# A change to a kernel

A Trainium2 kernel in raw Bass. Each change is traced through the code before it is run; then its result is given, and at the end why.

## The inputs

From the reference program:

~~~python
kernel_name = 'mk_flamingo_gated_d1_seqx_r4_4e4fe0'
~~~

The reference program's inputs, by name, type and shape:

~~~text
x: float32 [2, 1024, 256]
ctx_768: float32 [2, 64, 192]
g_xattn: float32 [1]
g_ffn: float32 [1]
L0_xattn_g_x: float32 [256]
L0_xattn_b_x: float32 [256]
L0_xattn_g_c: float32 [192]
L0_xattn_b_c: float32 [192]
L0_xattn_Wq: float32 [256, 1024]
L0_xattn_Wk: float32 [192, 1024]
L0_xattn_Wv: float32 [192, 1024]
L0_xattn_Wo: float32 [1024, 256]
L0_ffn_router_w: float32 [256, 8]
L0_ffn_router_b: float32 [8]
L0_ffn_w1: float32 [8, 256, 512]
L0_ffn_b1: float32 [8, 512]
L0_ffn_w2: float32 [8, 512, 256]
L0_ffn_b2: float32 [8, 256]
L0_ffn_sw1: float32 [2, 256, 512]
L0_ffn_sb1: float32 [2, 512]
L0_ffn_sw2: float32 [2, 512, 256]
L0_ffn_sb2: float32 [2, 256]
~~~

## The kernel

This version passes the check below. Parts that the changes do not touch are left out, as marked.

~~~python
import numpy as np
import concourse.bass as bass
from concourse import mybir
from contextlib import ExitStack
F32 = mybir.dt.float32
F32R = mybir.dt.float32r
I32 = mybir.dt.int32
U32 = mybir.dt.uint32
ALU = mybir.AluOpType
ACT = mybir.ActivationFunctionType
AX = mybir.AxisListType
P = 128
BATCH, SEQ, D = 2, 1024, 256
TOK = BATCH * SEQ
NT = TOK // P
TPB = SEQ // P
KD = D // P
H, DH, CTX, CDIM = 16, 64, 64, 192
NPAIR = H // 2
HJ = H * CTX
KC, CK = 2, CDIM // 2
E, S, HID = 8, 2, 512
# ... lines 23 to 32 left out
TPS = SUB // P
# ... lines 34 to 36 left out
BANK = 512
INNER = H * DH
# ... lines 39 to 45 stand in the diff
GROUP_OUT = 4
NAME_TILES = (E - 1) * NT + SLOT_TILES
NAME = 3
IN_FLIGHT = 4
BACK = 4
# ... lines 51 to 53 left out
def build(nc, x, ctx, g_xattn, g_ffn, g_x, b_x, g_c, b_c, Wq, Wk, Wv, Wo,
          router_w, router_b, w1, b1, w2, b2, sw1, sb1, sw2, sb2, out):
    st = ExitStack()
    with st:
        def sb(name, shape, dt=F32):
            return st.enter_context(nc.sbuf_tensor(name, shape, dt))
        def sem(name):
            return st.enter_context(nc.semaphore(name))
        psum = st.enter_context(nc.psum_tensor("psum", [P, 8 * BANK], F32))
        bank = [psum[:, i * BANK:(i + 1) * BANK] for i in range(8)]
# ... lines 64 to 67 left out
        HT_WORDS, W_WORDS, SW_WORDS = SHC * SUB, E * HC * D, S * KD * HID
        AT_X = 0
        AT_COLS = AT_X + NT * D
        AT_Y = AT_COLS + 2 * KD * SUB
        AT_YT = AT_Y + 2 * KC * INNER
        AT_W = AT_YT + KD * TOK
        AT_SW = AT_W + 2 * W_WORDS
# ... lines 75 to 86 left out
        xs_all = at_words("xs_all", [P, NT, D], AT_X)
# ... lines 88 to 90 left out
        A_WORDS = BATCH * KD * HJ
        A = split("A", [P, BATCH, KD, HJ], AT_W, AT_W + A_WORDS)
        VW = split("VW", [P, BATCH, NPAIR, D], AT_W + 2 * A_WORDS, AT_W + 3 * A_WORDS)
        w1_raw = at_words("w1_raw", [P, E, KD, HID], AT_W)
        w1_s = split("w1", [P, E, KD, HID], AT_W + W_WORDS, AT_W)
# ... lines 96 to 103 left out
        wv_sb = at_words("wv_sb", [P, KC, INNER], AT_Y + KC * INNER)
        wq_sb = at_words("wq_sb", [P, KD, INNER], AT_YT)
        wo_sb = at_words("wo_sb", [P, NPAIR, D], AT_YT + KD * INNER)
        b2_split = at_words("b2_split", [COPIES * GAP, D], AT_Y, F32R)
        def row_of(word, specs):
            got = []
            for name, shape, dt in specs:
                got.append(at_words(name, shape, word, dt))
# ... lines 112 to 120 stand in the diff
            ("zbuf", [P, 2, D], F32), ("xn_raw", [P, 2, KD, P], F32), ("xn_hi", [P, 2, KD, P], F32R),
            ("xn_lo", [P, 2, KD, P], F32R), ("pt_hi", [P, NPAIR, P], F32R), ("pt_lo", [P, NPAIR, P], F32R),
            ("ybuf", [P, 2, D], F32), ("yTb", [P, 2, KD, P], F32), ("vbd", [P, NPAIR, BATCH, P], F32)])
# ... lines 124 to 126 left out
        (vec_rows, cvec_rows, b2_rows, st1, ones, before, iota_e_i, iota_tile_i, iota_slot_i,
         iota_e, iota_tile, iota_slot, oh, chosen, run_a0, run_a1, run_b0, run_b1, run_e0, run_e1, full_tile, tiles_e,  tot, place, picked, pos_f, passed,
         emap_f, first_row, unused, two_u, ends_s, moved, moved_f, val, idx, prob, dif, ex, den, mv1, ve1, ra, rq, rb, r1, mx, sm, rinv, lg, v8, i8), end = row_of(scratch, [
# ... lines 130 to 148 left out
        assert AT_W2 <= scratch and end <= END, (scratch, end, END)
# ... lines 150 to 157 left out
        late = shared_buffers("late", AT_W + W_WORDS, AT_W + W_WORDS + 2 * KD * SUB)
        final = shared_buffers("final", AT_W + W_WORDS + SUB_WORDS, AT_W2)
        y_got = [at_words(f"y_got{i}", [P, NT, D], AT_W + i * NT * D) for i in range(2)]
        assert 2 * NT * D <= W_WORDS and SUB_WORDS + 2 * KD * SUB <= W_WORDS
        assert 4 * SUB + 2 * HT_WORDS <= W_WORDS
        (hs, hr, xsl, xsT_hi, xsT_lo, ysl, hr_hi, hr_lo, xsT2_lo), end = row_of(AT_STEP, [
            ("hs", [P, HID], F32), ("hr", [P, HC, P], F32), ("xsl", [P, 2, D], F32),
            ("xsT_hi", [P, KD, P], F32R), ("xsT_lo", [P, KD, P], F32R), ("ysl", [P, 2, D], F32),
            ("hr_hi", [P, 2, HC, P], F32R), ("hr_lo", [P, 2, HC, P], F32R), ("xsT2_lo", [P, KD, 2 * P], F32R)])
# ... lines 167 to 177 left out
        assert end <= AT_W2
# ... lines 179 to 204 left out
        bias_w = sb("bias_w", [P, 2, SUB], F32R)
        ld_ctx, ld_cvec, ld_v, ld_o, ld_small, ld_gate, ld_b2, rows_moved = (
# ... lines 207 to 215 stand in the diff
                             "b2_ready"))
        cmv_ready, cve_ready, crc_ready, cn_ready, cnt_psum, cnt_ready = (
            sem(n) for n in ("cmv_ready", "cve_ready", "crc_ready", "cn_ready", "cnt_psum", "cnt_ready"))
        kv_zeroed, cvec_psum, cvec_ready, vec_psum, vec_ready, kv_psum, kv_ready, wqt_psum, wqt_ready = (
            sem(n) for n in ("kv_zeroed", "cvec_psum", "cvec_ready", "vec_psum", "vec_ready", "kv_psum", "kv_ready",
                             "wqt_psum", "wqt_ready"))
        wqt_act = sem("wqt_act")
        fold_psum, fold_hi, fold_lo, vw_psum, vw_hi, vw_lo = (
            sem(n) for n in ("fold_psum", "fold_hi", "fold_lo", "vw_psum", "vw_hi", "vw_lo"))
        st1_ready, mv1_ready, r1_step, r1_ready, tg_ready, htg_ready = (
            sem(n) for n in ("st1_ready", "mv1_ready", "r1_step", "r1_ready", "tg_ready", "htg_ready"))
        z_ready, zt_psum, xn_raw_ready, xn_hi_ready, xn_ready, s_psum, max_ready, sub_ready, exp_ready = (
            sem(n) for n in ("z_ready", "zt_psum", "xn_raw_ready", "xn_hi_ready", "xn_ready", "s_psum", "max_ready",
                             "sub_ready", "exp_ready"))
        half_ready, sum_ready, rcp_ready, p_ready, pt_psum, pt_hi_ready, pt_lo_ready, o_psum = (
            sem(n) for n in ("half_ready", "sum_ready", "rcp_ready", "p_ready", "pt_psum", "pt_hi_ready", "pt_lo_ready",
                             "o_psum"))
        x1_ready, st2_ready, mv2_ready, ve2_ready, r2_ready, y_ready = (
            sem(n) for n in ("x1_ready", "st2_ready", "mv2_ready", "ve2_ready", "r2_ready", "y_ready"))
        y_kept = [sem(f"y_kept{i}") for i in range(2)]
        yt_psum, yt_ready, l_psum, l_ready, val_ready, idx_ready, top_kept = (
            sem(n) for n in ("yt_psum", "yt_ready", "l_psum", "l_ready", "val_ready", "idx_ready", "top_kept"))
        sw_hi_ready, sw_ready, w1_hi_ready, w1_ready, w2_hi_ready, w2_ready = (
            sem(n) for n in ("sw_hi_ready", "sw_ready", "w1_hi_ready", "w1_ready", "w2_hi_ready", "w2_ready"))
        tables_ready, rank_read, runs_ready = sem("tables_ready"), sem("rank_read"), sem("runs_ready")
        route, chosen_ready, count_psum, dif_ready, ex_ready, pos_ready, routed_all = (
            sem(n) for n in ("route", "chosen_ready", "count_psum", "dif_ready", "ex_ready", "pos_ready", "routed_all"))
        first_pair_used = sem("first_pair_used")
        cols_hi, cols_ready, comb_step, cur_ready, sh_psum, sh_raw, sh_hi, sh_lo, acc_psum, acc_free = (
            sem(n) for n in ("cols_hi", "cols_ready", "comb_step", "cur_ready", "sh_psum", "sh_raw",
                             "sh_hi", "sh_lo", "acc_psum", "acc_free"))
        names_ready, weights_kept, scattered = sem("names_ready"), sem("weights_kept"), sem("scattered")
        pair_summed, summed = sem("pair_summed"), sem("summed")
        table_loaded = [sem(f"table_loaded{i}") for i in range(IN_FLIGHT)]
        got = [sem(f"got{i}") for i in range(NT // GROUP_OUT)]
        xsl_loaded = [sem(f"xsl_loaded{i}") for i in range(2)]
        xsl2_loaded = [sem(f"xsl2_loaded{i}") for i in range(2)]
        half_used, sw_moved = (sem(n) for n in ("half_used", "sw_moved"))
        w1_moved = sem("w1_moved")
        xt_psum, xt_hi, xt_lo, b1_ready, h_psum, h_ready, ht_psum, ht_raw, ht_hi, ht_lo, ye_psum, ye_ready = (
            sem(n) for n in ("xt_psum", "xt_hi", "xt_lo", "b1_ready", "h_psum", "h_ready", "ht_psum", "ht_raw", "ht_hi",
                             "ht_lo", "ye_psum", "ye_ready"))
        y_stored = [sem(f"y_stored{i}") for i in range(2)]
        bias_psum = sem("bias_psum")
        out_ready, out_stored = sem("out_ready"), sem("out_stored")
        x_rows = x.rearrange("b (t p) d -> p (b t) d", p=P)
# ... lines 262 to 270 left out
        STEPS = range(-LEAD, NT + 3)
        LOOP0, LOOP1 = LEAD, NT - LEAD
# ... lines 273 to 287 stand in the diff
                    before[i]()
                step(i, i % 2, lambda t: 0 <= t < NT, i)
            with eng.Fori(0, (LOOP1 - LOOP0) // TOGETHER) as j:
                for u in range(TOGETHER):
                    step(LOOP0 + u + j * TOGETHER, u % 2, lambda t: True, None, u == 0)
            for i in range(LOOP1, STEPS.stop):
                if i in before:
                    before[i]()
                step(i, i % 2, lambda t: 0 <= t < NT, i)
        SW_PIECES = LOOP1 - LOOP0
        SW_PIECE = 2 * SW_WORDS // SW_PIECES
# ... lines 299 to 324 left out
        def routed(eng, step, double, before={}):
            for s in range(DOUBLE0):
                if s in before:
                    before[s]()
                step(s, s % 2)
# ... lines 330 to 335 left out
            for s in range(SINGLE1, SLOT_TILES):
                step(s, s % 2)
# ... lines 338 to 342 left out
        def group(g):
            return slice(g * GROUP_OUT, (g + 1) * GROUP_OUT)
# ... lines 345 to 347 left out
        def _(sp):
            sp.dma_start(ctx_sb[:, :], ctx.rearrange("b j c -> (b j) c")).then_inc(ld_ctx, 16)
            sp.dma_start(cvec_rows[KC:2 * KC, :], b_c.rearrange("(k p) -> k p", p=CK)).then_inc(ld_cvec, 16)
# ... lines 351 to 364 stand in the diff
            sp.dma_start(sw_raw[:, SW_WORDS:].rearrange("p (m n) -> p m n", m=SHC),
                         sw2.rearrange("s (m p) n -> p (s m) n", p=P)).then_inc(ld_sw, 16)
# ... lines 367 to 387 left out
            for t in range(NT - 4):
                keep_y(t)
                if t == LEAD:
# ... lines 391 to 403 left out
            for s in range(SLOT_TILES):
# ... lines 405 to 412 left out
                if n >= 0:
                    for i in range(2):
# ... lines 415 to 418 left out
                        piece = slice((2 * n + i) * SW_WORDS // BACK, (2 * n + i + 1) * SW_WORDS // BACK)
                        sp.dma_start(sw_s[1][:, piece].bitcast(F32), sw_lo_kept[:, piece]).then_inc(sw_moved, 16)
# ... lines 421 to 426 left out
            def store_late(c):
                for t in range(c * TPS, (c + 1) * TPS):
                    sp.wait_ge(out_ready, t - EARLY * TPS + 1)
                    sp.dma_start(out_rows[:, t, :], xs_all[:, t, :]).then_inc(out_stored, 16)
            for n, g in enumerate(GROUPS_OUT[1:]):
                sp.wait_ge(summed, n + 2)
                sp.dma_start(out_rows[:, group(g), :], xs_all[:, group(g), :]).then_inc(out_stored, 16)
# ... lines 434 to 438 left out
        def _(pool):
# ... lines 440 to 442 left out
            pool.wait_ge(consts_a, 3)
            nc.gpsimd.affine_select(out=ident[:, :], in_=ones[:, :], compare_op=ALU.is_equal, fill=0.0, base=0,
# ... lines 445 to 451 stand in the diff
            nc.gpsimd.tensor_tensor(rc[:, :], vec[:, :], minus_half[:, 0:1], ALU.pow).then_inc(crc_ready, 1)
            nc.gpsimd.iota(iota_e_i[:, :], [[1, E]], base=0, channel_multiplier=0).then_inc(counters, 1)
# ... lines 454 to 467 left out
            def twice_first(n_group):
                first, end = GROUPS[n_group]
                g, n = slice(first, end), n_group * 6
                pool.wait_ge(mv1_ready, end)
                nc.gpsimd.tensor_scalar(ve1[:, g], mv1[:, g, 1], EPS, None, ALU.add).then_inc(r1_step, 1)
                pool.wait_ge(r1_step, n + 1)
                nc.gpsimd.tensor_tensor(ra[:, g], ve1[:, g], minus_half[:, g], ALU.pow).then_inc(r1_step, 1)
                pool.wait_ge(r1_step, n + 2)
                nc.gpsimd.tensor_tensor(rq[:, g], ra[:, g], ra[:, g], ALU.mult).then_inc(r1_step, 1)
            def twice_last(n_group):
                first, end = GROUPS[n_group]
                g, n = slice(first, end), n_group * 6
                pool.wait_ge(r1_step, n + 3)
                nc.gpsimd.tensor_tensor(rq[:, g], rq[:, g], mv1[:, g, 1], ALU.mult).then_inc(r1_step, 1)
                pool.wait_ge(r1_step, n + 4)
                nc.gpsimd.tensor_scalar(rq[:, g], rq[:, g], EPS, None, ALU.add).then_inc(r1_step, 1)
                pool.wait_ge(r1_step, n + 5)
                nc.gpsimd.tensor_tensor(rb[:, g], rq[:, g], minus_half[:, g], ALU.pow).then_inc(r1_step, 1)
                pool.wait_ge(r1_step, n + 6)
                nc.gpsimd.tensor_tensor(r1[:, g], ra[:, g], rb[:, g], ALU.mult).then_inc(r1_ready, 1)
            def twice(n_group):
                twice_first(n_group)
                twice_last(n_group)
            def beside_last():
# ... lines 492 to 497 stand in the diff
                    if has(i - 1):
# ... lines 499 to 503 left out
                def halves():
                    if has(i + 1):
# ... lines 506 to 508 left out
                        nc.gpsimd.tensor_tensor(half_sum[:, :, :], Eb[q][:, :, 0:CTX // 2], Eb[q][:, :, CTX // 2:], ALU.add
# ... lines 510 to 516 left out
                def normalise():
                    if has(i + 1):
                        pool.wait_ge(rcp_ready, i + 2)
                        for g in range(2):
                            heads = slice(g * H // 2, (g + 1) * H // 2)
                            nc.gpsimd.tensor_tensor(Eb[q][:, heads, :], Eb[q][:, heads, :],
                                                    rinv[:, q, heads].unsqueeze(2).broadcast_to([P, H // 2, CTX]), ALU.mult
                                                    ).then_inc(p_ready, 1)
                def split_columns():
                    if has(i + 3):
                        pool.wait_ge(xn_hi_ready, i + 4)
                        nc.gpsimd.tensor_tensor(xn_lo[:, q, :, :], xn_raw[:, q, :, :], xn_hi[:, q, :, :].bitcast(F32),
                                                ALU.subtract).then_inc(xn_ready, 1)
                if fixed == 0:
                    split_columns()
                    normalise()
                else:
# ... lines 534 to 542 stand in the diff
                    nc.gpsimd.tensor_tensor(sw_s[1][:, piece], sw_raw[:, piece], sw_s[0][:, piece].bitcast(F32),
                                            ALU.subtract).then_inc(sw_ready, 1)
            cols_h, cols_l = early[0]
            def columns_rest(c):
                pool.wait_ge(cols_hi, c + 1)
                nc.gpsimd.tensor_tensor(cols_l[:, :, :, :], yT[:, c * TPS:(c + 1) * TPS, :, :],
                                        cols_h[:, :, :, :].bitcast(F32), ALU.subtract).then_inc(cols_ready, 1)
            turns = [(n, k, t) for n in range(len(RANKED)) for k in range(TOPK) for t in range(NT)[RANKED[n]]]
            def name(first, end):
                for n, k, t in turns[first:end]:
                    pool.wait_ge(pos_ready, n * TOPK + k + 1)
                    if (n, k, t) == turns[0]:
                        pool.wait_ge(names_filled, 16)
                        pool.wait_ge(names_ready, 2 * TOPK)
# ... lines 557 to 563 stand in the diff
                name(n, n + NAMED_PACE)
            def gather(s):
# ... lines 566 to 623 left out
        def _(act):
# ... lines 625 to 633 left out
            nc.scalar.activation(cvec_col[:, :], bank[CVEC_BANK][0:CK, 0:NCVEC], ACT.Copy).then_inc(cvec_ready, 1)
            act.wait_ge(cvec_ready, 1)
            act.wait_ge(cnt_psum, 1)
            nc.scalar.activation(cnT[0:CK, 0, :], bank[CN_BANKS[0]][0:CK, 0:P], ACT.Identity,
                                 bias=bc_col[:, 0:1], scale=gc_col[:, 0:1]).then_inc(cnt_ready, 1)
            def blocks(dst, n, src, scale):
                act.wait_ge(kv_psum, n + 1)
                g = n % 2
                src = src[:, :].rearrange("p (c b j) -> p c b j", c=NPAIR // 2, b=BATCH)
                for a in range(2):
# ... lines 644 to 652 stand in the diff
                                     bank[WQ_BANK + n].rearrange("p (c k n) -> p c k n", c=2, k=KD), ACT.Copy
                                     ).then_inc(wqt_act, 1)
# ... lines 655 to 669 stand in the diff
                for n in pieces:
                    b, c = VW_ORDER[n]
                    act.wait_ge(vw_psum, n + 1)
                    nc.scalar.activation(VW[0][:, b, c:c + 2, :],
                                         bank[VW_BANKS[n]].rearrange("p (c n) -> p c n", c=2),
                                         ACT.Copy).then_inc(vw_hi, 1)
# ... lines 676 to 678 left out
            def step(i, par, has, fixed, turn=False):
# ... lines 680 to 686 left out
                if has(i):
                    if fixed is None or i >= 1:
                        act.wait_ge(o_psum, i)
                    for g in range(2):
                        act.wait_ge(pt_psum, i * 2 + (g + 1))
                        last = nc.scalar.activation(pt_hi[:, g * 4:(g + 1) * 4, :],
                                                    bank[6 + g][:, :].rearrange("p (c n) -> p c n", c=4), ACT.Copy)
# ... lines 694 to 701 left out
                if has(i + 3):
# ... lines 703 to 705 left out
                    for k in range(KD):
                        last = nc.scalar.activation(xn_raw[:, q, k, :], bank[0][:, k * P:(k + 1) * P], ACT.Identity,
                                                    bias=bx_col[:, k:k + 1], scale=gx_col[:, k:k + 1])
                    last.then_inc(xn_raw_ready, 1)
                    act.wait_ge(xn_raw_ready, i + 4)
                    nc.scalar.activation(xn_hi[:, q, :, :], xn_raw[:, q, :, :], ACT.Copy).then_inc(xn_hi_ready, 1)
# ... lines 712 to 727 left out
                if fixed is None:
                    act.wait_ge(ld_sw, 32)
                    piece = bass.ds((i - LOOP0) * SW_PIECE, SW_PIECE)
                    nc.scalar.activation(sw_s[0][:, piece], sw_raw[:, piece], ACT.Copy).then_inc(sw_hi_ready, 1)
            def columns(c, buffers):
                nc.scalar.activation(buffers[0][0][:, :, :, :], yT[:, bass.ds(c * TPS, TPS), :, :], ACT.Copy
                                     ).then_inc(cols_hi, 1)
            def w1_copy(e):
                if e == 0:
                    act.wait_ge(ld_w1, 16)
                nc.scalar.activation(w1_s[0][:, e, :, :], w1_raw[:, e, :, :], ACT.Copy).then_inc(w1_hi_ready, 1)
            W2_FREE = {1: 0, 2: 0, 3: 0, 4: 0, 5: 2, 6: 4, 7: 6, 0: 6}
            def w2_copy(e):
# ... lines 741 to 744 left out
                nc.scalar.activation(w2_s[0][:, e, :, :], w2_raw[:, e, :, :], ACT.Copy).then_inc(w2_hi_ready, 1)
# ... lines 746 to 751 left out
            def activations_kept(c, j, buffers):
                _, stage, (hT_h, _) = buffers
                act.wait_ge(sh_raw, c * PAIRS + (j + 1))
                nc.scalar.activation(hT_h[:, 2 * j:2 * j + 2, :], stage[:, j % 2, :, :], ACT.Copy).then_inc(sh_hi, 1)
            def shared(c, buffers, pairs=range(PAIRS), copies=(), ahead=None):
                for j in pairs:
# ... lines 758 to 767 left out
                        due = copies if j == PAIRS - 1 else ()
                    else:
# ... lines 770 to 778 stand in the diff
                warm_gelu()
                act.wait_ge(sh_psum, 1)
# ... lines 781 to 786 left out
                first_columns()
            def first_columns():
# ... lines 789 to 795 stand in the diff
            act.wait_ge(yt_ready, NT)
            columns(1, early)
# ... lines 798 to 805 left out
            def turned(s, par):
                act.wait_ge(xt_psum, s + 1)
                nc.scalar.activation(xsT_hi[:, :, :], bank[par][:, 0:D].rearrange("p (k n) -> p k n", k=KD), ACT.Copy
                                     ).then_inc(xt_hi, 1)
            def output(s, par):
# ... lines 811 to 813 left out
                nc.scalar.activation(ysl[:, par, :], bank[6 + par][:, 0:D], ACT.Identity,
                                     scale=table[:, at(s), 2:3].rearrange("p a c -> p (a c)")).then_inc(ye_ready, 1)
            def turned_wide(s, par):
                act.wait_ge(xt_psum, s + 2)
                nc.scalar.activation(xsT2_hi[:, :, :], bank[par][:, 0:2 * D].rearrange("p (k n) -> p k n", k=KD), ACT.Copy
                                     ).then_inc(xt_hi, 2)
            def step(s, par):
# ... lines 821 to 844 left out
                nc.scalar.activation(hr_hi[:, par, :, :], hr[:, :, :], ACT.Copy).then_inc(ht_hi, 1)
            def double(d, par, s, j):
# ... lines 847 to 853 left out
                def kept(h):
# ... lines 855 to 861 left out
                    nc.scalar.activation(hr2_hi[:, 2 * h:2 * h + 2, :], hr2[:, :, :], ACT.Copy).then_inc(ht_hi, 1)
# ... lines 863 to 878 left out
            routed(act, step, double)
# ... lines 880 to 885 left out
        def _(pe):
# ... lines 887 to 891 left out
            def context():
# ... lines 893 to 897 left out
                for k in range(KC):
                    nc.tensor.transpose(bank[CN_BANKS[k]][0:CK, 0:P], cn[:, k * CK:(k + 1) * CK], ident[:, :]
                                        ).then_inc(cnt_psum, 1)
            def heads(w, g, out):
                for u in range(4):
                    c = g * 4 + u
                    for k in range(KC):
                        last = nc.tensor.matmul(out[:, u * P:(u + 1) * P], w[0:CK, k, c * P:(c + 1) * P],
                                                cnT[0:CK, k, :], start=(k == 0), stop=(k == KC - 1))
                last.then_inc(kv_psum, 1)
# ... lines 908 to 910 left out
            for g in range(2):
                pe.wait_ge(ld_k[g], 16)
                heads(wk_sb, g, bank[K_BANKS[g]])
            for n in range(4):
                if n % (4 // NQ) == 0:
                    pe.wait_ge(ld_q[n // (4 // NQ)], 16)
                for u in range(4):
                    c, k = n * 2 + u // 2, u % 2
                    last = nc.tensor.transpose(bank[WQ_BANK + n][:, u * P:(u + 1) * P], wq_sb[:, k, c * P:(c + 1) * P],
                                               ident[:, :])
# ... lines 921 to 957 stand in the diff
                        last = nc.tensor.matmul(bank[VW_BANKS[n]][:, u * D:(u + 1) * D],
                                                vbd[:, c0 + u, b, :], wo_sb[:, c0 + u, :], start=True, stop=True)
                    last.then_inc(vw_psum, 1)
                pe.wait_ge(vw_lo, VW_BANKS.index(0) + 1)
                pe.wait_ge(ld_b2, (2 + 2 * COPIES) * 16)
            def step(i, par, has, fixed, turn=False):
                q = 1 - par
                def weights():
                    if has(i):
                        for c in range(NPAIR):
                            if c == 0 and fixed == 0:
                                pe.wait_ge(vw_lo, VW_BANKS.index(7) + 1)
                            if c % 4 == 0:
                                pe.wait_ge(p_ready, i * 2 + (c // 4 + 1))
                            if c == NPAIR // 2 and (fixed is None or i >= 2):
# ... lines 973 to 986 left out
                        last.then_inc(zt_psum, 1)
                def scores_ahead(halves=range(2)):
# ... lines 989 to 995 stand in the diff
                            if fixed == 0:
# ... lines 997 to 1002 stand in the diff
                                    last = nc.tensor.matmul(bank[2 + 2 * par + g][:, :], x_part[:, par, k, :],
# ... lines 1004 to 1038 left out
                def output(parts, start, stop):
                    b = i // TPB
                    n = 0
                    for p_part, v_part in parts:
                        for c in range(NPAIR):
# ... lines 1044 to 1092 left out
            def projection(buffers, acc):
                _, _, (hT_h, hT_l) = buffers
                def products(j, h_part, w_parts, start=False, stop=False, tiles=range(TPS)):
                    for t in tiles:
# ... lines 1097 to 1111 left out
            def project(c, buffers, with_bias=True, with_later=False, acc=ACC, bias=None, ahead=None):
# ... lines 1113 to 1116 left out
                for j in range(PAIRS):
# ... lines 1118 to 1125 left out
                    if j >= 1:
                        pe.wait_ge(sh_lo, c * PAIRS + j)
# ... lines 1128 to 1136 stand in the diff
                group = chosen[:, RANKED[n], :].rearrange("p t e -> p (t e)")
                nc.tensor.matmul(ahead, before[:, :], group, start=True, stop=True)
# ... lines 1139 to 1148 left out
            def project_first(j, tiles):
                pe.wait_ge(sh_hi, j + 1)
                products(j, hT_h, sw2_s, start=(j == 0), tiles=tiles)
            def project_first_rest(j, tiles):
# ... lines 1153 to 1159 stand in the diff
                project_first(j, range(TPS))
                project_first_rest(j - 2, range(1, TPS) if j == 2 else range(TPS))
# ... lines 1162 to 1194 left out
            def turn_wide(rows, loaded, times, s, par):
# ... lines 1196 to 1244 left out
            def step(s, par):
# ... lines 1246 to 1282 left out
            def double(d, par, s, j):
# ... lines 1284 to 1289 left out
                for m in range(HC):
                    n, half = 0, m // 2
# ... lines 1292 to 1321 left out
            routed(pe, step, double)
# ... lines 1323 to 1333 left out
        def _(dve):
# ... lines 1335 to 1337 left out
            nc.vector.bn_stats(stc[:, :], ctx_sb[:, :]).then_inc(cmv_ready, 1)
# ... lines 1339 to 1341 left out
            nc.vector.tensor_scalar(cn[:, :], ctx_sb[:, :], mvc[:, 0:1], rc[:, 0:1], ALU.subtract, ALU.mult
                                    ).then_inc(cn_ready, 1)
            TABLES = 11
            def rank_tables():
# ... lines 1346 to 1349 left out
                nc.vector.tensor_scalar(cnT[0:CK, 1, :], bank[CN_BANKS[1]][0:CK, 0:P], gc_col[:, 1:2], bc_col[:, 1:2],
# ... lines 1351 to 1358 left out
                dve.wait_ge(tables_ready, TABLES - 1)
                nc.vector.tensor_scalar(first_row[:, :], iota_e[:, :], float(TOK), None, ALU.mult).then_inc(tables_ready, 1)
# ... lines 1361 to 1391 stand in the diff
                    dve.wait_ge(vw_psum, n + 1)
                    dve.wait_ge(vw_hi, n + 1)
                    nc.vector.tensor_tensor(VW[1][:, b, c:c + 2, :], bank[VW_BANKS[n]].rearrange("p (c n) -> p c n", c=2),
                                            VW[0][:, b, c:c + 2, :].bitcast(F32), ALU.subtract).then_inc(vw_lo, 1)
            def small_things():
# ... lines 1397 to 1399 left out
                r = slice(2 * GAP, 3 * GAP)
                nc.vector.tensor_tensor(b2_split[r, :], b2_rows[r, :], b2_split[r, :].bitcast(F32), ALU.subtract
# ... lines 1402 to 1405 left out
            def step(i, par, has, fixed, turn=False):
                q = 1 - par
                scores = psum[:, (2 + 2 * par) * BANK:(4 + 2 * par) * BANK].rearrange("p (h j) -> p h j", h=H)
                def rows():
                    if has(i - 1):
# ... lines 1411 to 1414 left out
                        row = xs_all[:, at(i - 1), :].rearrange("p a d -> p (a d)")
                        nc.vector.tensor_scalar(ybuf[:, q, :], row, mv2[:, q, 0:1], r2[:, q:q + 1], ALU.subtract, ALU.mult
# ... lines 1417 to 1422 left out
                if has(i - 1):
                    dve.wait_ge(o_psum, i)
                    row = xs_all[:, at(i - 1), :].rearrange("p a d -> p (a d)")
                    nc.vector.scalar_tensor_tensor(row, bank[1][:, 0:D], tg[:, 0:1], row, ALU.mult, ALU.add
                                                   ).then_inc(x1_ready, 1)
                    alone()
# ... lines 1429 to 1436 stand in the diff
                        dve.wait_ge(zt_psum, i + 3)
                    t = i + 4
                    nc.vector.tensor_scalar(zbuf[:, par, :], xs_all[:, at(t), :].rearrange("p a d -> p (a d)"),
# ... lines 1440 to 1447 stand in the diff
                    nc.vector.bn_aggr(mv2[:, q, :], st2[:, q, :]).then_inc(mv2_ready, 1)
                if fixed == NT - 1:
                    rank(0)
                    position(0, 0)
                if has(i):
                    dve.wait_ge(pt_psum, i * 2 + 2)
                    dve.wait_ge(pt_hi_ready, i + 1)
                    nc.vector.tensor_tensor(pt_lo[:, :, :], psum[:, 6 * BANK:8 * BANK].rearrange("p (c n) -> p c n", c=NPAIR),
                                            pt_hi[:, :, :].bitcast(F32), ALU.subtract).then_inc(pt_lo_ready, 1)
                if turn or fixed in ROWS_FIRST:
                    rows()
# ... lines 1459 to 1473 left out
                if not turn and fixed not in ROWS_FIRST:
                    rows()
# ... lines 1476 to 1485 left out
                if has(i + 2):
# ... lines 1487 to 1489 left out
                    nc.vector.tensor_tensor(Eb[par][:, :, :], scores, mx[:, par, :].unsqueeze(2).broadcast_to([P, H, CTX]),
                                            ALU.subtract).then_inc(sub_ready, 1)
                if has(i - 2):
# ... lines 1493 to 1499 stand in the diff
                count[0] += 1
                ins.then_inc(route, 1)
                dve.wait_ge(route, count[0])
            def columns_rest(c, buffers):
                cols_h, cols_l = buffers[0]
                dve.wait_ge(cols_hi, c + 1)
                nc.vector.tensor_tensor(cols_l[:, :, :, :], yT[:, bass.ds(c * TPS, TPS), :, :],
                                        cols_h[:, :, :, :].bitcast(F32), ALU.subtract).then_inc(cols_ready, 1)
            def hidden_rest(c, j, buffers):
                _, stage, (hT_h, hT_l) = buffers
                dve.wait_ge(sh_hi, c * PAIRS + (j + 1))
                pair = slice(2 * j, 2 * j + 2)
                nc.vector.tensor_tensor(hT_l[:, pair, :], stage[:, j % 2, :, :], hT_h[:, pair, :].bitcast(F32),
                                        ALU.subtract).then_inc(sh_lo, 1)
            def choose(n):
# ... lines 1515 to 1518 left out
                nc.vector.tensor_tensor(dif[:, g], val[:, g, 1], val[:, g, 0], ALU.subtract).then_inc(dif_ready, 1)
# ... lines 1520 to 1533 left out
            def read_counts(n, ahead, totals):
# ... lines 1535 to 1537 left out
                link(nc.vector.tensor_tensor(tot[:, g, :], totals,
                                             first_row[:, :].unsqueeze(1).broadcast_to([P, RANK_TILES, E]), ALU.subtract))
                nc.vector.tensor_copy(run_t[n][0][:, PADT:, :], totals).then_inc(runs_ready, 1)
                nc.vector.tensor_tensor(place[:, g, :], ahead, tot[:, g, :], ALU.subtract).then_inc(rank_read, 1)
# ... lines 1542 to 1569 left out
            def bias_weights(c, *later):
                tiles = [comb[:, bass.ds(b * TPS, TPS), :] for b in (c, *later)]
# ... lines 1572 to 1662 left out
            def w2_rest(e):
                dve.wait_ge(w2_hi_ready, W2_SPLIT.index(e) + 1)
                nc.vector.tensor_tensor(w2_s[1][:, e, :, :], w2_raw[:, e, :, :], w2_s[0][:, e, :, :].bitcast(F32),
                                        ALU.subtract).then_inc(w2_ready, 1)
            def w1_rest(e):
                dve.wait_ge(w1_hi_ready, e + 1)
                nc.vector.tensor_tensor(w1_s[1][:, e, :, :], w1_raw[:, e, :, :], w1_s[0][:, e, :, :].bitcast(F32),
                                        ALU.subtract).then_inc(w1_ready, 1)
# ... lines 1671 to 1693 left out
            def turned(s, par):
                dve.wait_ge(xt_hi, s + 1)
                nc.vector.tensor_tensor(xsT_lo[:, :, :], bank[par][:, 0:D].rearrange("p (k n) -> p k n", k=KD),
                                        xsT_hi[:, :, :].bitcast(F32), ALU.subtract).then_inc(xt_lo, 1)
# ... lines 1698 to 1701 left out
            def turned_wide(s, par):
                dve.wait_ge(xt_hi, s + 2)
                nc.vector.tensor_tensor(xsT2_lo[:, :, :], bank[par][:, 0:2 * D].rearrange("p (k n) -> p k n", k=KD),
                                        xsT2_hi[:, :, :].bitcast(F32), ALU.subtract).then_inc(xt_lo, 2)
# ... lines 1706 to 1717 left out
            def step(s, par):
# ... lines 1719 to 1742 left out
            def double(d, par, s, j):
                def half_left(h):
                    dve.wait_ge(ht_hi, s + (h + 1))
                    nc.vector.tensor_tensor(hr2_lo[:, 2 * h:2 * h + 2, :], hr2[:, :, :], hr2_hi[:, 2 * h:2 * h + 2, :].bitcast(F32),
                                            ALU.subtract).then_inc(ht_lo, 1)
# ... lines 1748 to 1787 left out
            def add_last(c, acc):
                for t in range(TPS):
                    dve.wait_ge(acc_psum, c * TPS + (t + 1))
                    nc.vector.scalar_tensor_tensor(xs_all[:, c * TPS + t, :], bank[acc + t][:, 0:D], half_tg[:, 0:1],
                                                   xs_all[:, c * TPS + t, :], ALU.mult, ALU.add).then_inc(out_ready, 1)
# ... lines 1793 to 1819 left out
~~~

## The check

Each version is built for the chip and then run in the instruction-level simulator with its race detector on. The run must end, and the outputs must be finite and agree with the reference within bounds. A version can fail by a data race, a semaphore race, a deadlock, NaN or inf, wrong values, a read of memory that it has not written, or a refusal by the build. The simulator fills memory that was never written with NaN and refuses most reads of bytes that still belong to an earlier tile.

## Change 1, to the kernel above

~~~diff
--- before.py
+++ after.py
@@ -39,7 +39,8 @@
 EPS = 1e-5
 SCALE = 1.0 / np.sqrt(DH)
 BIAS_ROWS = E + S
-GROUPS = ((0, 4), (4, 8), (8, NT))
+GROUPS = ((0, 2), (2, 4), (4, 8), (8, NT))
+X_PIECES = ((0, 2), (2, 4), (4, 8), (8, 12), (12, NT))
 RANK_TILES = NT // 2
 RANKED = (slice(0, RANK_TILES), slice(RANK_TILES, NT))
 LEAD = 4
@@ -112,9 +113,9 @@
                 word += int(np.prod(shape[1:]))
                 word = -(-word // 8) * 8
             return got, word
-        (ctx_sb, cn, cnT, kbd, wqT), end = row_of(AT_W + 2 * A_WORDS, [
+        (ctx_sb, cn, cnT, kT, wqT), end = row_of(AT_W + 2 * A_WORDS, [
             ("ctx_sb", [P, CDIM], F32), ("cn", [P, CDIM], F32), ("cnT", [P, KC, P], F32),
-            ("kbd", [P, NPAIR, BATCH, P], F32), ("wqT", [P, NPAIR, KD, P], F32)])
+            ("kT", [P, NPAIR, BATCH * CTX], F32), ("wqT", [P, NPAIR, KD, P], F32)])
         assert end <= AT_W + 4 * A_WORDS
         (Eb0, Eb1, half_sum, zbuf, xn_raw, xn_hi, xn_lo, pt_hi, pt_lo, ybuf, yTb, vbd), scratch = row_of(AT_STEP, [
             ("Eb0", [P, H, CTX], F32), ("Eb1", [P, H, CTX], F32), ("half_sum", [P, H, CTX // 2], F32),
@@ -207,9 +208,9 @@
             sem(n) for n in ("ld_ctx", "ld_cvec", "ld_v", "ld_o", "ld_small", "ld_gate", "ld_b2", "rows_moved"))
         NK = 2
         ld_k = [sem(f"ld_k{i}") for i in range(NK)]
-        NX, NQ = 4, 2
+        NQ = 2
         ld_q = [sem(f"ld_q{i}") for i in range(NQ)]
-        ld_x = [sem(f"ld_x{i}") for i in range(NX)]
+        ld_x = [sem(f"ld_x{i}") for i in range(len(X_PIECES))]
         ld_sw, ld_w1, ld_w2 = (sem(n) for n in ("ld_sw", "ld_w1", "ld_w2"))
         consts, consts_a, counters, zeros_ready, names_filled, rows_zeroed, b2_hi, b2_ready = (
             sem(n) for n in ("consts", "consts_a", "counters", "zeros_ready", "names_filled", "rows_zeroed", "b2_hi",
@@ -273,15 +274,19 @@
         ROWS_FIRST = (NT - 2, NT - 1, NT)
         TOGETHER = 4
         WQ_BANK, K_BANKS, VEC_BANK = 1, (5, 6), 7
-        WQ_DVE, WQ_ACT = (0, 1), (2, 3)
+        WQ_DVE, WQ_ACT = (0, 2), (1, 3)
         CVEC_BANK, CN_BANKS = 2, (0, 3)
         WARM, WARM_CVEC, WARM_MORE = 8, 4, 5
-        FOLD_BANK, FOLDS = 1, 8
-        FOLD_HALVES = (range(0, FOLDS // 2), range(FOLDS // 2, FOLDS))
-        V_BANKS = (6, 7)
+        FOLD_BANKS = (5, 6, 1, 2, 3, 4, 5, 6)
+        FOLDS = len(FOLD_BANKS)
+        V_BANKS = (7, 1)
         VW_BANKS = (4, 5, 0, 1, 6, 7, 2, 3)
         VW_AHEAD, VW_FIRST = 2, 4
         VW_ORDER = ((0, 0), (0, 2), (1, 0), (1, 2), (0, 4), (0, 6), (1, 4), (1, 6))
+        def fold_part(part, n):
+            half, k, a = n // 4, n // 2 % 2, n % 2
+            return part[:, :, k, :].rearrange("p b (c a j) -> p b c a j", a=2, j=CTX
+                                              )[:, :, half * 4:half * 4 + 4, a, :].rearrange("p b c j -> p c b j")
         def attention(eng, step, before={}):
             for i in range(STEPS.start, LOOP0):
                 if i in before:
@@ -351,14 +356,16 @@
             for i in range(NK):
                 piece = slice(i * INNER // NK, (i + 1) * INNER // NK)
                 sp.dma_start(wk_sb[0:CK, :, piece], Wk[:, piece].rearrange("(k p) n -> p k n", p=CK)).then_inc(ld_k[i], 16)
+            def load_x(i):
+                tiles = slice(*X_PIECES[i])
+                sp.dma_start(xs_all[:, tiles, :], x_rows[:, tiles, :]).then_inc(ld_x[i], 16)
             for i in range(NQ):
                 piece = slice(i * INNER // NQ, (i + 1) * INNER // NQ)
                 sp.dma_start(wq_sb[:, :, piece], Wq[:, piece].rearrange("(k p) n -> p k n", p=P)).then_inc(ld_q[i], 16)
-            n = NT // NX
-            sp.dma_start(xs_all[:, 0:n, :], x_rows[:, 0:n, :]).then_inc(ld_x[0], 16)
+                load_x(i)
             sp.dma_start(wv_sb[0:CK], Wv.rearrange("(k p) n -> p k n", p=CK)).then_inc(ld_v, 16)
-            for i in range(1, NX):
-                sp.dma_start(xs_all[:, i * n:(i + 1) * n, :], x_rows[:, i * n:(i + 1) * n, :]).then_inc(ld_x[i], 16)
+            for i in range(NQ, len(X_PIECES)):
+                load_x(i)
             sp.dma_start(wo_sb[:, :, :], Wo.rearrange("(c p) n -> p c n", p=P)).then_inc(ld_o, 16)
             sp.dma_start(sw_raw[:, 0:SW_WORDS].rearrange("p (s k n) -> p s k n", s=S, k=KD),
                          sw1.rearrange("s (k p) n -> p s k n", p=P)).then_inc(ld_sw, 16)
@@ -445,7 +452,6 @@
                                     pattern=[[-1, P]], channel_multiplier=1).then_inc(consts, 1)
             nc.gpsimd.affine_select(out=before[:, :], in_=ones[:, :], compare_op=ALU.is_gt, fill=0.0, base=0,
                                     pattern=[[1, P]], channel_multiplier=-1).then_inc(consts, 1)
-            nc.gpsimd.memset(kbd[:, :, :, :], 0.0).then_inc(kv_zeroed, 1)
             pool.wait_ge(cmv_ready, 2)
             nc.gpsimd.tensor_scalar(vec[:, :], mvc[:, 1:2], EPS, None, ALU.add).then_inc(cve_ready, 1)
             pool.wait_ge(cve_ready, 1)
@@ -492,6 +498,7 @@
                 columns_rest(0)
             nc.gpsimd.memset(vbd[:, :, :, :], 0.0).then_inc(kv_zeroed, 1)
             twice(0)
+            twice(1)
             def step(i, par, has, fixed, turn=False):
                 q = 1 - par
                 def scale_rows():
@@ -534,9 +541,9 @@
                     normalise()
                     split_columns()
                 if fixed == -2:
-                    twice_first(2)
+                    twice_first(3)
                 if fixed == -1:
-                    twice_last(2)
+                    twice_last(3)
                 if fixed is None:
                     piece = bass.ds((i - LOOP0) * SW_PIECE, SW_PIECE)
                     pool.wait_ge(sw_hi_ready, i - (LOOP0 - 1))
@@ -557,7 +564,7 @@
                     pool.wait_ge(weights_kept, n + 1)
                     nc.gpsimd.indirect_dma_start(names, bass.IndirectOffsetOnAxis(ap=pos[:, k, t:t + 1], axis=0),
                                                  named[:, k, t, :], None).then_inc(scattered, 16)
-            attention(pool, step, {-2: lambda: twice(1), NT - 3: beside_last})
+            attention(pool, step, {-2: lambda: twice(2), NT - 3: beside_last})
             name(0, NAMED_FIRST)
             for n in range(NAMED_FIRST, len(turns), NAMED_PACE):
                 pool.wait_ge(sh_hi, NAMED_FROM + (n - NAMED_FIRST) // NAMED_PACE)
@@ -644,9 +651,10 @@
                     rows = slice(a * DH, (a + 1) * DH)
                     nc.scalar.activation(dst[rows, g * 4:(g + 1) * 4, :, a * CTX:(a + 1) * CTX], src[rows],
                                          ACT.Copy, scale=float(scale)).then_inc(kv_ready, 1)
-            act.wait_ge(kv_zeroed, 1)
-            for n in range(2):
-                blocks(kbd, n, bank[K_BANKS[n]], SCALE)
+            for g in range(2):
+                act.wait_ge(kv_psum, g + 1)
+                nc.scalar.activation(kT[:, g * 4:(g + 1) * 4, :], bank[K_BANKS[g]].rearrange("p (c n) -> p c n", c=4),
+                                     ACT.Copy, scale=float(SCALE)).then_inc(kv_ready, 1)
             for n in WQ_ACT:
                 act.wait_ge(wqt_psum, n + 1)
                 nc.scalar.activation(wqT[:, n * 2:(n + 1) * 2, :, :],
@@ -655,15 +663,14 @@
             act.wait_ge(vec_psum, 1)
             nc.scalar.activation(vec_col[:, :], bank[VEC_BANK][:, 0:NVEC], ACT.Copy).then_inc(vec_ready, 1)
             act.wait_ge(vec_ready, 1)
-            def fold_out(half):
-                for n in FOLD_HALVES[half]:
-                    act.wait_ge(fold_psum, n + 1)
-                    k, c = n // 4, (n % 4) * 2
-                    nc.scalar.activation(A[0][:, :, k, c * P:(c + 2) * P].rearrange("p b (c n) -> p c b n", c=2),
-                                         bank[FOLD_BANK + n % 4].rearrange("p (c b n) -> p c b n", c=2, b=BATCH), ACT.Copy
-                                         ).then_inc(fold_hi, 1)
+            def fold_out(banks):
+                for n in banks:
+                    act.wait_ge(fold_psum, n // 2 + 1)
+                    nc.scalar.activation(fold_part(A[0], n), bank[FOLD_BANKS[n]].rearrange("p (c b j) -> p c b j", c=4, b=BATCH),
+                                         ACT.Copy).then_inc(fold_hi, 1)
             def values_blocks():
-                act.wait_ge(kv_zeroed, 2)
+                fold_out(range(FOLDS - 2, FOLDS))
+                act.wait_ge(kv_zeroed, 1)
                 for n in range(2):
                     blocks(vbd, 2 + n, bank[V_BANKS[n]], 1.0)
             def values_out(pieces):
@@ -770,9 +777,8 @@
                         due = copies[2:] if j == PAIRS - 1 else copies[j:j + 1] if j < 2 else ()
                     for copy in due:
                         copy()
-            def fold_all_out():
-                fold_out(0)
-                fold_out(1)
+            def fold_most_out():
+                fold_out(range(FOLDS - 2))
             def warm_gelu():
                 nc.scalar.activation(warm[:, :], minus_half[:, 0:1], ACT.Gelu)
             def first_pair():
@@ -789,7 +795,7 @@
                 act.wait_ge(yt_ready, TPS)
                 act.wait_ge(names_filled, 16)
                 columns(0, early)
-            attention(act, step, {-3: fold_all_out, -2: values_blocks,
+            attention(act, step, {-3: fold_most_out, -2: values_blocks,
                                   NT - 3: exponent_and_columns, NT - 1: first_pair,
                                   NT: lambda: shared(0, early, range(1, 2)),
                                   NT + 1: lambda: shared(0, early, range(2, PAIRS))})
@@ -921,37 +927,40 @@
                 last.then_inc(wqt_psum, 1)
             pe.wait_ge(ld_small, 64)
             nc.tensor.transpose(bank[VEC_BANK][:, 0:NVEC], vec_rows[:, :], ident[0:NVEC, 0:NVEC]).then_inc(vec_psum, 1)
-            def fold(half):
-                for n in FOLD_HALVES[half]:
-                    if n in WQ_DVE:
-                        pe.wait_ge(wqt_ready, WQ_DVE.index(n) + 1)
-                    if n in WQ_ACT:
-                        pe.wait_ge(wqt_act, WQ_ACT.index(n) + 1)
+            def fold():
+                for n in range(FOLDS // 2):
+                    half, k = n // 2, n % 2
                     if n == 0:
                         pe.wait_ge(kv_ready, 2)
-                    if n == 2:
-                        pe.wait_ge(kv_ready, 4)
-                    if n >= 4:
-                        pe.wait_ge(fold_lo, n - 3)
-                    for u in range(2):
-                        k, c = n // 4, (n % 4) * 2 + u
-                        last = nc.tensor.matmul(bank[FOLD_BANK + n % 4][:, u * 2 * P:(u + 1) * 2 * P], wqT[:, c, k, :],
-                                                kbd[:, c, :, :], start=True, stop=True)
+                    if FOLD_BANKS[2 * n] in FOLD_BANKS[:2 * n]:
+                        pe.wait_ge(fold_lo, FOLD_BANKS.index(FOLD_BANKS[2 * n]) + 2)
+                    for u in range(4):
+                        if k == 0 and u == 0:
+                            pe.wait_ge(wqt_ready, half + 1)
+                        if k == 0 and u == (0 if half else 2):
+                            pe.wait_ge(wqt_act, half + 1)
+                        for a in range(2):
+                            rows = slice(a * DH, (a + 1) * DH)
+                            last = nc.tensor.matmul(bank[FOLD_BANKS[2 * n + a]][:, u * P:(u + 1) * P],
+                                                    wqT[rows, half * 4 + u, k, :], kT[rows, half * 4 + u, :],
+                                                    start=True, stop=True)
                     last.then_inc(fold_psum, 1)
-            def value_heads():
-                pe.wait_ge(ld_v, 16)
-                pe.wait_ge(vec_ready, 1)
-                for g in range(2):
-                    heads(wv_sb, g, bank[V_BANKS[g]])
+            def value_heads(g):
+                if g == 0:
+                    pe.wait_ge(ld_v, 16)
+                    pe.wait_ge(vec_ready, 1)
+                else:
+                    pe.wait_ge(fold_lo, FOLD_BANKS.index(V_BANKS[g]) + 1)
+                heads(wv_sb, g, bank[V_BANKS[g]])
             def values():
                 pe.wait_ge(ld_o, 16)
                 for n, (b, c0) in enumerate(VW_ORDER):
                     if n == 0:
-                        pe.wait_ge(kv_ready, 6)
+                        pe.wait_ge(kv_ready, 4)
                     if VW_BANKS[n] == 0:
                         pe.wait_ge(xn_raw_ready, 2)
-                    if n == 4:
-                        pe.wait_ge(kv_ready, 8)
+                    if n == VW_BANKS.index(V_BANKS[1]):
+                        pe.wait_ge(kv_ready, 6)
                     if VW_BANKS[n] == 2:
                         pe.wait_ge(sub_ready, 1)
                     for u in range(2):
@@ -989,7 +998,7 @@
                     if has(i + 2):
                         if 0 in halves:
                             if fixed == -2:
-                                pe.wait_ge(fold_lo, FOLDS)
+                                pe.wait_ge(fold_lo, FOLDS // 2)
                             pe.wait_ge(xn_ready, i + 3)
                             if fixed is None or i >= 0:
                                 pe.wait_ge(sub_ready, i + 1)
@@ -997,6 +1006,9 @@
                                 pe.wait_ge(vw_lo, 8)
                         b = (i + 2) // TPB
                         for g in halves:
+                            if fixed == -2 and g == 1:
+                                value_heads(1)
+                                pe.wait_ge(fold_lo, FOLDS)
                             n = 0
                             for x_part, a_part in ((xn_hi, A[0]), (xn_hi, A[1]), (xn_lo, A[0])):
                                 for k in range(KD):
@@ -1128,9 +1140,6 @@
                         products(j - 1, hT_l, sw2_s[0:1])
                 pe.wait_ge(sh_lo, c * PAIRS + PAIRS)
                 products(PAIRS - 1, hT_l, sw2_s[0:1], stop=True)
-            def fold_all():
-                fold(0)
-                fold(1)
             COUNTS = RANK_TILES * E
             def count_choices(n, ahead, totals):
                 pe.wait_ge(chosen_ready, n + 1)
@@ -1153,7 +1162,7 @@
                 pe.wait_ge(sh_lo, j + 1)
                 products(j, hT_l, sw2_s[0:1], tiles=tiles)
             products, hT_h, hT_l, _ = projection(early, ACC)
-            attention(pe, step, {-3: fold_all, -2: value_heads, -1: values})
+            attention(pe, step, {-3: fold, -2: lambda: value_heads(0), -1: values})
             for j in range(2):
                 project_first(j, range(1, TPS))
             for j in range(2, PAIRS):
@@ -1361,31 +1370,32 @@
             rank_tables()
             def statistics(first, end):
                 for t in range(first, end):
-                    if t % (NT // NX) == 0:
-                        dve.wait_ge(ld_x[t // (NT // NX)], 16)
+                    for i, piece in enumerate(X_PIECES):
+                        if t == piece[0]:
+                            dve.wait_ge(ld_x[i], 16)
                     nc.vector.bn_stats(st1[:, t, :], xs_all[:, t, :]).then_inc(st1_ready, 1)
             def moments(first, end):
                 for t in range(first, end):
                     dve.wait_ge(st1_ready, t + 1)
                     nc.vector.bn_aggr(mv1[:, t, :], st1[:, t, :]).then_inc(mv1_ready, 1)
+            statistics(*GROUPS[0])
+            moments(*GROUPS[0])
             for n in WQ_DVE:
                 dve.wait_ge(wqt_psum, n + 1)
                 src = bank[WQ_BANK + n].rearrange("p (c k n) -> p c k n", c=2, k=KD)
                 nc.vector.tensor_copy(wqT[:, n * 2:(n + 1) * 2, :, :], src).then_inc(wqt_ready, 1)
-            statistics(*GROUPS[0])
-            moments(*GROUPS[0])
-            def fold_rest(half):
-                for n in FOLD_HALVES[half]:
-                    dve.wait_ge(fold_psum, n + 1)
+            statistics(*GROUPS[1])
+            moments(*GROUPS[1])
+            def fold_rest(banks):
+                for n in banks:
+                    dve.wait_ge(fold_psum, n // 2 + 1)
                     dve.wait_ge(fold_hi, n + 1)
-                    k, c = n // 4, (n % 4) * 2
-                    part = [a[:, :, k, c * P:(c + 2) * P].rearrange("p b (c n) -> p c b n", c=2) for a in A]
-                    nc.vector.tensor_tensor(part[1], bank[FOLD_BANK + n % 4].rearrange("p (c b n) -> p c b n", c=2, b=BATCH),
-                                            part[0].bitcast(F32), ALU.subtract).then_inc(fold_lo, 1)
+                    nc.vector.tensor_tensor(fold_part(A[1], n), bank[FOLD_BANKS[n]].rearrange("p (c b j) -> p c b j", c=4, b=BATCH),
+                                            fold_part(A[0], n).bitcast(F32), ALU.subtract).then_inc(fold_lo, 1)
             def fold_and_statistics():
-                fold_rest(1)
-                statistics(*GROUPS[1])
-                moments(*GROUPS[1])
+                fold_rest(range(2, FOLDS))
+                statistics(*GROUPS[2])
+                moments(*GROUPS[2])
             def values_rest(pieces):
                 for n in pieces:
                     b, c = VW_ORDER[n]
@@ -1429,8 +1439,10 @@
                     dve.wait_ge(x1_ready, i)
                     nc.vector.bn_stats(st2[:, q, :], row).then_inc(st2_ready, 1)
                 if has(i + 4):
-                    if fixed == 0:
+                    if fixed == GROUPS[1][0] - LEAD:
                         dve.wait_ge(r1_ready, 2)
+                    if fixed == GROUPS[2][0] - LEAD:
+                        dve.wait_ge(r1_ready, 3)
                     if fixed == LOOP0 - 1:
                         dve.wait_ge(r1_ready, len(GROUPS))
                     if fixed is None or i >= -2:
@@ -1440,8 +1452,8 @@
                                             mv1[:, at(t), 0:1].rearrange("p a d -> p (a d)"), r1[:, at(t)],
                                             ALU.subtract, ALU.mult).then_inc(z_ready, 1)
                 if fixed == -2:
-                    statistics(*GROUPS[2])
-                    moments(*GROUPS[2])
+                    statistics(*GROUPS[3])
+                    moments(*GROUPS[3])
                 if has(i - 1):
                     alone()
                     dve.wait_ge(st2_ready, i)
@@ -1493,7 +1505,7 @@
                     alone()
                     dve.wait_ge(val_ready, i - 1)
                     nc.vector.max_index(i8[:, par, :], v8[:, par, :], lg[:, par, :]).then_inc(idx_ready, 1)
-            fold_rest(0)
+            fold_rest(range(0, 2))
             dve.wait_ge(r1_ready, 1)
             count = [0]
             def link(ins):
~~~

### Trace

1. The hunks, in order.
 - GROUPS becomes four groups; X_PIECES gives five x loads.
 - `kbd` (2048 words) becomes `kT` (1024 words); `wqT` slides down behind it.
 - `ld_x` has five semaphores and `NX` goes.
 - WQ_DVE/WQ_ACT become (0,2)/(1,3). FOLD_BANKS is (5,6,1,2,3,4,5,6), V_BANKS is (7,1), and `fold_part` is added.
 - SP interleaves x pieces 0 and 1 with the two Wq pieces.
 - Pool drops the `kbd` memset, adds `twice(1)`, and renumbers its groups.
 - ACT writes `kT`, does six folds at -3 and two inside `values_blocks`; `kv_zeroed` is awaited at 1.
 - PE folds with 64-row matmuls, `value_heads(g)` is split, and the `kv_ready` thresholds change.
 - PE scores wait `fold_lo` at 4, then at 8 between the halves.
 - DVE reorders statistics against `wqT` copies, splits `fold_rest` 2 and 6, and changes the `r1_ready` waits.

2. Fold arithmetic. `heads` leaves K in bank 5 or 6 with rows (a d) and columns u*128 + (b j). The copy `kT[:, g*4:(g+1)*4, :]` with scale SCALE keeps that layout. Each matmul takes `wqT[rows, half*4+u, k, :]`, [64,128], and `kT[rows, half*4+u, :]`, [64,128], giving [128,128] with columns (b j). The old block diagonal put a*CTX+j in the A column, c*128+a*64+j. `fold_part` splits HJ as (c a j), picks `half*4:half*4+4` and `a`, and permutes to p c b j. For n=5: half 1, k 0, a 1. PE trip n//2=2 has half 1, k 0, and bank FOLD_BANKS[5]=4 is a=1. These agree. All eight (half,k,a) triples are covered, so A is complete. Zeros are no longer needed because each 64-row contraction holds one head.

3. Is the row tiling legal? Rows start at 0 and 64, and the two row tiles go to different banks (2n and 2n+1). The Trainium skill's PSUM page says different row tiles may not access one bank at the same time; within a trip 5/6, 1/2, 3/4 and 5/6 are separate. From one trip to the next a bank recurs only at n=3, after a wait. Every matmul has start=True and nothing accumulates, so the cleared bits cost nothing.

4. Bank reuse in `fold`.
 - n=0 writes 5,6: `kv_ready` 2 means both `kT` copies have read K_BANKS.
 - At u=0 `wqt_ready` 1 (chunk 0, bank 1), at u=2 `wqt_act` 1 (chunk 1, bank 2). Chunk n holds c=2n,2n+1, so u=0,1 need chunk 0 and u=2,3 chunk 1.
 - n=1 writes 1,2: both chunks are already evacuated.
 - n=2 writes 3,4: at u=0 both `wqt_ready` 2 (chunk 2, bank 3) and `wqt_act` 2 (chunk 3, bank 4).
 - n=3: bank 5 recurs, index 0, wait `fold_lo` 2. That covers folds 0 and 1, banks 5 and 6, and DVE reads each after `fold_hi`, so ACT's read is covered too.
 `fold_psum` n//2+1 fires on the last matmul of a trip, and the TensorE page says matmuls complete in program order.

5. Scores at i=-2, par 0, use banks 2 and 3. Half 0 reads A columns 0..511, c 0..3, folds 0..3: `fold_lo` 4 covers them, and bank 2 is fold 3. Half 1 follows `fold_lo` 8, which covers folds 4..7 and bank 3.

6. Value banks. Bank 7 was VEC_BANK; `vec_ready` 1 is awaited at g=0. Bank 1 is fold 2; the wait is index(1)+1=3. `kv_ready` now runs 2 (kT), 4 (vbd 0..3), 6 (vbd 4..7). `values` waits 4 at n=0, for c0 0 and 2; at VW_BANKS.index(1)=3 it waits 6, which frees bank 1 and also precedes n=4, c0=4. Bank 7 is n=5, covered by 4. Banks 4, 5 and 6 follow `fold_lo` 8 in PE order. `kv_psum` still runs 1 to 4, matching `blocks(vbd, 2 + n, ...)`. `vbd` zeroing is now the only printed `kv_zeroed` increment, so 1 is its own mark.

7. Could the split ACT folds make a cycle? Folds 6 and 7 come after ACT step -3, which needs `zt_psum` 1, hence PE step -3, hence `z_ready` 1 from DVE step -4. DVE issues `fold_rest(range(0, 2))` before the loop, which needs only folds 0 and 1. `fold_and_statistics` now needs `fold_hi` 8; its hook index is in lines left out. At -3 or -2 it comes after step -4 and no cycle forms; at -4 it would make one. Nothing printed places it at -4.
 PE's n=3 waits only `fold_lo` 2, so `fold` ends before step -3. ACT then waits `kv_psum` 3, issued before PE step -2, and `kv_psum` 4, issued after score half 0, which needs `fold_lo` 4 and `xn_ready` 1. The latter comes from ACT step -3 and Pool step -3, both ahead. No cycle appears on the printed lines.

8. Aliased space. VW high starts at AT_W+2*A_WORDS with 4096 words. `ctx_sb`, `cn`, `cnT` take 640, `kT` runs 640..1664, `wqT` 1664..3712. VW is first written after `vw_psum` 1, and PE issues that after `fold` and after `value_heads(1)`, the last `cnT` reader. In-order completion on PE closes it. `wv_sb` is now read until step -2; the printed alias `b2_split` at AT_Y is 256 words, below its start at AT_Y+2048.

9. Statistics. t=0,2,4,8,12 match the five piece starts, each awaited. Group 0 moves ahead of the `wqT` copy; SP's printed loads need nothing from it. Pool uses n=n_group*6: six `r1_step` increments per group, waits at 7..12 for group 1. `twice(1)` needs `mv1_ready` 4, given before DVE's fold work. z tile 2 is at fixed=-2 and waits `r1_ready` 2; tile 4 at 0 waits 3; tile 7 at 3 waits 4, ahead of tile 8. `twice(2)` at -2 needs `mv1_ready` 8 from `fold_and_statistics`; group 3 needs 16 from DVE step -2, whose z waits only group 1. Program order on Pool serves them.

10. Operands. ACT and DVE carry three free dimensions as before, with one PSUM input, fp32 at aligned starts, all 128 partitions. Pool has no PSUM operand. Nothing new is read before its writer.

11. Weighing. No fault followed from any step. The riskiest access is `value_heads(1)` into bank 1 together with `values` reusing that bank; `fold_lo` 3 and `kv_ready` 6 close it. The residual doubt is the unprinted hook index and unprinted uses of altered names. The forecast is a pass.

Verdict before the run: it passes the check (chance of passing: 85 in 100).

### Result

The version passed the check. It also gave the right result on a Trainium2 chip.

## Why change 1 passed

A near version failed with a data race:

~~~text
PsumBankConflict: PSUM bank conflict (core 0): PE WRITE(psum) and the earlier Activation READ(psum) both use PSUM bank 4, partitions 0-31, and nothing orders them: the earlier instruction is Activation instruction #12 and engine PE is only synchronized with Activation instructions through #11.
Prior Instruction I-1495 : ACT Activation wait:S[wqt_psum]>=4 out=[dt.float32@wqT_75_set+1536:[[2048, 128], [1, 512]]] in=[dt.float32@psum_set+2048:[[4096, 128], [1, 512]], 0, 1, 0] func=ActivationFunctionType.Copy  update:S[wqt_act]++1
[cut]
~~~

From that version to this one:

~~~diff
--- before.py
+++ after.py
@@ -938,5 +938,5 @@
                         if k == 0 and u == 0:
                             pe.wait_ge(wqt_ready, half + 1)
-                        if k == 0 and u == 2:
+                        if k == 0 and u == (0 if half else 2):
                             pe.wait_ge(wqt_act, half + 1)
                         for a in range(2):
~~~

The easiest place to break is the third trip of `fold()`, n=2. The new FOLD_BANKS sends it to banks 3 and 4. With WQ_BANK 1, the transposed Wq chunks lie in banks 1 to 4. Chunk 3 is in bank 4, and ACT copies it out as the second of `WQ_ACT` = (1, 3). So the first matmul with a=1 at u=0 overwrites bank 4. Its `wqT` operand comes only from chunk 2, whose copy `wqt_ready` covers, and its `kT` operand is covered by `kv_ready` 2, so the data dependency alone does not ask for `wqt_act` 2.

The line `if k == 0 and u == (0 if half else 2):` places that wait at u=0 for half 1. In half 0, banks 5 and 6 hold no chunk, and u=2 is early enough.

The near version waited at u=2 in both halves. Its message names this pair: a PE write against the Activation read of bank 4, which waits `wqt_psum` >= 4 and increments `wqt_act`. PE was synchronized only through ACT #11, one instruction short of #12.

The deciding rule is stated in the message and on the Trainium skill's PSUM page: two engines on one bank and quadrant must be ordered. For the passing version, the chip gave the right result; the near version on a chip is not run.

The trace in hindsight. Step 4 decided it: at n=2 it lists banks 3 and 4 and requires at u=0 both `wqt_ready` 2 (chunk 2, bank 3) and `wqt_act` 2 (chunk 3, bank 4), and the second of these is the wait that the near version placed only at u=2. Step 11 ranks bank 1 as the riskiest access, while the near run points at bank 4. Step 7 left the DVE hook index of `fold_and_statistics` open because its line is left out; the result settles that no deadlock arises there. It also settles the doubt in step 11 about unprinted uses of the altered names.

To carry over. When outputs are moved onto PSUM banks that still hold another engine's unread input, check the wait before the first write to each bank, separately from the wait for the operands: here the operand was ready at u=0 while nothing yet ordered ACT's read of bank 4 before the write.
